# A change to a kernel

A Trainium2 kernel in raw Bass. Each change is traced through the code before it is run; then its result is given, and at the end why.

## The inputs

From the reference program:

~~~python
kernel_name = 'mk_perceiver_d1_seqx_r2_c8b27d'
~~~

The reference program's inputs, by name, type and shape:

~~~text
x: float32 [1, 512, 512]
ctx_1024: float32 [1, 8192, 512]
fside_BxSxS2_0: float32 [1, 512, 8192]
L0_xattn_Wq: float32 [512, 512]
L0_xattn_bq: float32 [512]
L0_xattn_Wk: float32 [512, 512]
L0_xattn_bk: float32 [512]
L0_xattn_Wv: float32 [512, 512]
L0_xattn_bv: float32 [512]
L0_xattn_beta_risk: float32 []
L0_xattn_beta_prio: float32 []
L0_xattn_beta_impl: float32 []
L0_attn_W_qkv: float32 [1536, 512]
L0_attn_b_qkv: float32 [1536]
L0_ffn_gate_w: float32 [8, 512]
L0_ffn_experts_gate_up: float32 [8, 1408, 512]
L0_ffn_experts_down: float32 [8, 512, 704]
L0_ffn_shared_gate_w: float32 [1408, 512]
L0_ffn_shared_up_w: float32 [1408, 512]
L0_ffn_shared_down_w: float32 [512, 1408]
L0_ffn_shared_expert_gate_w: float32 [1, 512]
~~~

## The kernel

This version passes the check below. Parts that the changes do not touch are left out, as marked.

~~~python
from contextlib import ExitStack
import concourse.bass as bass
from concourse import mybir
F32 = mybir.dt.float32
F32R = mybir.dt.float32r
ALU = mybir.AluOpType
ACT = mybir.ActivationFunctionType
AX_X = mybir.AxisListType.X
P = 128
D = 512
S = 512
T = 8192
KC = D // P
ST = S // P
CT = T // P
# ... lines 16 to 35 stand in the diff
        base = 16512
        def at(name, shape, dt, kb):
            return nc.alloc_sbuf_tensor_at(name, shape, dt, offset=base + int(kb * KB))
        def sem(name):
            return scope.enter_context(nc.semaphore(name))
        x = at("x", [P, ST, D], F32, 0)
        ident = at("ident", [P, P], F32, 8)
        ones = at("ones", [P, P], F32, 8.5)
        causal = at("causal", [P, P], F32, 9)
# ... lines 45 to 55 left out
        rinv = at("rinv", [P, ST], F32, 10.5)
        betas = at("betas", [P, 3], F32, 10.53125)
        lg = at("lg", [P, ST, E + 1], F32, 10.5625)
# ... lines 59 to 64 stand in the diff
        shift = at("shift", [P, S], F32, 30)
        ring1 = at("ring1", [P, U, 2, D], F32, 32)
        ring2 = at("ring2", [P, R2, 2, D], F32, 48)
# ... lines 68 to 71 left out
        p32 = at("p32", [P, 2, 2, S], F32, 32)
        p_hi = at("p_hi", [P, 2, 2, S], F32R, 40)
        p_lo = at("p_lo", [P, 2, 2, S], F32R, 64)
# ... lines 75 to 81 stand in the diff
        wk_lo = at("wk_lo", [P, KC, D], F32R, 100)
        wq = at("wq", [P, KC, D], F32, 116)
# ... lines 84 to 103 left out
        ln = at("ln", [P, ST, D], F32, 174)
# ... lines 105 to 109 left out
        kT = at("kT", [P, KC, S], F32, 20)
        v = at("v", [P, ST, D], F32, 32)
# ... lines 112 to 139 stand in the diff
        lnT_psum, lnT_ready = sem("lnT_psum"), sem("lnT_ready")
        wqhi_ready, wqlo_ready, wkhi_ready, wklo_ready = sem("wqhi_ready"), sem("wqlo_ready"), sem("wkhi_ready"), sem("wklo_ready")
        lnT_lo_ready, q_psum, q_ready, qlo_ready = sem("lnT_lo_ready"), sem("q_psum"), sem("q_ready"), sem("qlo_ready")
        qk_psum, qk_ready = sem("qk_psum"), sem("qk_ready")
        late_hi, late_lo, cT_lo_ready = sem("late_hi"), sem("late_lo"), sem("cT_lo_ready")
# ... lines 145 to 147 left out
        maxT_psum, diag_ready, maxb_psum, shift_ready = sem("maxT_psum"), sem("diag_ready"), sem("maxb_psum"), sem("shift_ready")
        shifted, exp_done, p_hi_ready, p_lo_ready, summed = sem("shifted"), sem("exp_done"), sem("p_hi_ready"), sem("p_lo_ready"), sem("summed")
        hi2_ready, lo2_ready, pv_done = sem("hi2_ready"), sem("lo2_ready"), sem("pv_done")
        sum_psum, cT_even, cT_odd, o_psum = sem("sum_psum"), sem("cT_even"), sem("cT_odd"), sem("o_psum")
        sum_read = sem("sum_read")
# ... lines 153 to 166 stand in the diff
            sp.dma_start(x[:, :, :], x_in.rearrange("(t p) d -> p t d", p=P)).then_inc(x_loaded, 16)
            sp.dma_start(wq[:, :, :], wq_in).then_inc(wq_loaded, 16)
            sp.dma_start(wk[:, :, :], wk_in).then_inc(wk_loaded, 16)
            for s in range(U):
                sp.dma_start(ring1[:, s, :, :], stream1[s]).then_inc(ring1_full[s], 16)
# ... lines 172 to 177 left out
            def refill2(first, last):
                with sp.Fori(first, last) as g:
                    for s in range(R2):
                        sp.wait_ge(lo2_ready, g * R2 + (s - R2 + 1))
                        sp.dma_start(ring2[:, s, :, :], ctx_in[g * R2 + s]).then_inc(ring2_full[s], 16)
            refill2(1, 4)
            sp.wait_ge(exp_done, 6)
            sp.dma_start(wqkv[:, :, :], wqkv_in).then_inc(wqkv_loaded, 16)
# ... lines 186 to 201 stand in the diff
            sp.wait_ge(out_stored, 16 * ST)
        @block.gpsimd
        def _(pool):
            steps = [0]
            def step(ins):
                steps[0] += 1
                ins.then_inc(pool_step, 1)
                pool.wait_ge(pool_step, steps[0])
            step(pool.memset(ident[:, :], 0.0))
            step(pool.affine_select(out=ident[:, :], in_=ident[:, :], compare_op=ALU.not_equal, fill=1.0,
                                    base=0, pattern=[[-1, P]], channel_multiplier=1))
            step(pool.memset(ones[:, :], 1.0))
            step(pool.memset(causal[:, :], 0.0))
            step(pool.affine_select(out=causal[:, :], in_=causal[:, :], compare_op=ALU.is_ge, fill=NEG,
                                    base=0, pattern=[[-1, P]], channel_multiplier=1))
            step(pool.memset(lower[:, :], 1.0))
            low = lower[:, :].rearrange("p (e j) -> p e j", j=E)
            pool.affine_select(out=low, in_=low, compare_op=ALU.is_gt, fill=0.0,
                               base=0, pattern=[[1, E], [-1, E]], channel_multiplier=0).then_inc(consts_ready, 1)
# ... lines 221 to 232 left out
            for k in range(KC):
                pool.wait_ge(late_hi, k + 1)
                pool.tensor_tensor(wqkv_lo[:, k, :], wqkv[:, k, :], wqkv_hi[:, k, :].bitcast(F32),
                                   ALU.subtract).then_inc(late_lo, 1)
            for k in range(0, KC, 2):
# ... lines 238 to 248 stand in the diff
            act.dma_start(betas[:, :], betas_in.to_broadcast([P, 3])).then_inc(small_loaded, 16)
            act.dma_start(gate[:, :, :], gate_in).then_inc(small_loaded, 16)
            act.dma_start(bv_b[:, :], bv_in.to_broadcast([P, D])).then_inc(small_loaded, 16)
# ... lines 252 to 254 left out
            def evacuate_lnT(n, i, st, to, bank):
                cut = slice(st * P, (st + 1) * P)
                act.wait_ge(lnT_psum, (n - 1) * ST + i + 1)
                turned = ps[:, bank + st, :].rearrange("p (k c) -> p k c", k=KC)
# ... lines 259 to 321 left out
            def evacuate_pT(n, i):
                w = (i + 1) * P
                act.wait_ge(pT_psum, n + 1)
                act.activation(pT[:, i, 0:w], ps[:, i, 0:w], ACT.Copy).then_inc(pT_ready, 1)
            for n, i in enumerate(DOWN):
                exponentials(n, i)
# ... lines 328 to 364 stand in the diff
            pe.sem_inc(pv_done, 2)
            pe.sem_inc(down_done, CREDIT)
            def turn_ln(n, i, st, src, bank):
                pe.wait_ge(ln_ready, (n - 1) * ST + i + 1)
                for k in range(KC):
                    mm = pe.transpose(ps[:, bank + st, k * P:(k + 1) * P], src[:, st, k * P:(k + 1) * P],
                                      ident[:, :])
                mm.then_inc(lnT_psum, 1)
            def product(bank, width, lhs, rhs, terms):
                for k in range(terms):
                    mm = pe.matmul(ps[:, bank, 0:width], lhs(k), rhs(k), start=(k == 0), stop=(k == terms - 1))
                return mm
            def split_product(bank, width, lhs, rhs, terms):
                for k in range(terms):
                    (lh, ll), (rh, rl) = lhs(k), rhs(k)
                    pe.matmul(ps[:, bank, 0:width], lh, rh, start=(k == 0), stop=False)
                    pe.matmul(ps[:, bank, 0:width], lh, rl, start=False, stop=False)
                    mm = pe.matmul(ps[:, bank, 0:width], ll, rh, start=False, stop=(k == terms - 1))
                return mm
            def both(hi, lo, k, a, b):
                return hi[:, k, a:b], lo[:, k, a:b]
# ... lines 386 to 493 left out
            def turn_probs(n, i):
                pe.wait_ge(probs_ready, n + 1)
                for k in range(i + 1):
                    mm = pe.transpose(ps[:, i, k * P:(k + 1) * P], probs[:, i, k * P:(k + 1) * P], ident[:, :])
# ... lines 498 to 506 left out
            for n, st in enumerate(DOWN):
                turn_ln(3, n, st, ln, 0)
            for n, st in enumerate(DOWN):
                pe.wait_ge(lnT_ready, 2 * ST + n + 1)
                for k in range(KC):
# ... lines 512 to 563 stand in the diff
            def step(ins):
                steps[0] += 1
                ins.then_inc(dve_step, 1)
                dve.wait_ge(dve_step, steps[0])
# ... lines 568 to 580 left out
            def low_lnT(n, i, st, hi, lo, bank):
                cut = slice(st * P, (st + 1) * P)
                dve.wait_ge(lnT_ready, (n - 1) * ST + i + 1)
                turned = ps[:, bank + st, :].rearrange("p (k c) -> p k c", k=KC)
# ... lines 585 to 713 left out
            ge = cmp_ge[:, :, :].rearrange("p t (e j) -> p t e j", j=E)
            dve.tensor_tensor(gt, other, own, ALU.is_gt)
            step(dve.tensor_tensor(ge, other, own, ALU.is_ge))
            step(dve.tensor_tensor(cmp_ge[:, :, :], cmp_ge[:, :, :],
# ... lines 718 to 772 stand in the diff
           L0_ffn_shared_down_w, L0_ffn_shared_expert_gate_w):
    import numpy as np
    import concourse.bacc as bacc
    from concourse.bass_utils import run_bass_kernel_spmd
    def rows(w):
        w = np.asarray(w)
        return w.reshape(w.shape[0] // P, P, w.shape[1]).transpose(1, 0, 2)
    def columns(b):
        return np.asarray(b).reshape(-1, P).T
    ctx = np.asarray(ctx_1024)[0].reshape(CT, P, KC, P)
# ... lines 783 to 795 stand in the diff
        "stream1": stream1,
        "ctx_in": ctx.reshape(CT // 2, 2, P, D).transpose(0, 2, 1, 3),
        "wq_in": rows(np.asarray(L0_xattn_Wq).T),
        "wk_in": rows(L0_xattn_Wk),
# ... lines 800 to 806 stand in the diff
        "betas_in": np.stack([np.asarray(L0_xattn_beta_risk), np.asarray(L0_xattn_beta_prio),
                              np.asarray(L0_xattn_beta_impl)]).reshape(1, 3),
    }
    given = {name: np.ascontiguousarray(a) for name, a in given.items()}
# ... lines 811 to 814 left out
    perceiver_layer(nc, out=result, **args)
    r = run_bass_kernel_spmd(nc, [given], core_ids=[0])
    return r.results[0]["result"].reshape(1, S, D)
~~~

## The check

Each version is built for the chip and then run in the instruction-level simulator with its race detector on. The run must end, and the outputs must be finite and agree with the reference within bounds. A version can fail by a data race, a semaphore race, a deadlock, NaN or inf, wrong values, a read of memory that it has not written, or a refusal by the build. The simulator fills memory that was never written with NaN and refuses most reads of bytes that still belong to an earlier tile.

## Change 1, to the kernel above

~~~diff
--- before.py
+++ after.py
@@ -16,20 +16,22 @@
 U = 4
 E = 8
 NI = 704
-GROUPS = E // 2 + 1
-GT = 2 * NI // P
-MIX = NI // P
-WB = 3 * (E // 2) + 1
+SH = 11
+ET = 6
+HALF = NI - (ET - 1) * P
+CAP = 256
+RAW = 6
+FAR = 1024.0
 EPS = 1e-5
 SCALE = float(D) ** -0.5
 NEG = -1.0e30
-WB_BANKS = (4, 6, 7)
-HL = 4
+HL = 3
 R2 = 4
 DOWN = tuple(reversed(range(ST)))
 SB = 4
-CREDIT = 4
-def perceiver_layer(nc, x_in, stream1, ctx_in, wq_in, wk_in, wv_in, wqkv_in, gate_in, ffn_in,
+CREDIT = 3
+def perceiver_layer(nc, x_in, stream1, ctx_in, wq_in, wk_in, wv_in, wqkv_in, gate_in, shared_in, full_in,
+                    half_up_in, half_down_in,
                     cols_in, bv_in, bqkv_in, betas_in, out):
     with ExitStack() as scope:
         KB = 1024
@@ -59,6 +61,9 @@
         ex = at("ex", [P, ST, E + 1], F32, 10.75)
         wn = at("wn", [P, ST, E + 1], F32, 11)
         rank = at("rank", [P, ST, E], F32, 11.25)
+        taken = at("taken", [P, ST, E], F32, 11.375)
+        zero16 = at("zero16", [P, P], mybir.dt.bfloat16, 11.5)
+        place = at("place", [P, ST, E + 1], F32, 11.75)
         qk_hi = at("qk_hi", [P, KC, S], F32R, 12)
         qk_lo = at("qk_lo", [P, KC, S], F32R, 20)
         runmax = at("runmax", [P, S], F32, 28)
@@ -75,7 +80,6 @@
         expsum = at("expsum", [P, 2, S], F32, 72)
         att = at("att", [P, CT, S], F32, 76)
         qb = at("qb", [P, S], F32, 204)
-        zero16 = at("zero16", [P, P], mybir.dt.bfloat16, 206)
         wq_hi = at("wq_hi", [P, KC, D], F32R, 76)
         wq_lo = at("wq_lo", [P, KC, D], F32R, 84)
         wk_hi = at("wk_hi", [P, KC, D], F32R, 92)
@@ -112,28 +116,47 @@
         probs = at("probs", [P, ST, S], F32, 40)
         pT = at("pT", [P, ST, S], F32, 48)
         bqkv_b = at("bqkv_b", [P, D], F32, 198)
-        raw = at("raw", [P, GT, 3, D], F32, 108)
         w_hi = at("w_hi", [P, HL, 3, D], F32R, 12)
-        w_lo = at("w_lo", [P, HL, 3, D], F32R, 36)
-        h_hi = at("h_hi", [P, 2, S], F32R, 60)
-        h_lo = at("h_lo", [P, 2, S], F32R, 64)
-        gated = at("gated", [P, 2, S], F32, 68)
-        hid32 = at("hid32", [P, 2, S], F32, 72)
-        ln3T = at("ln3T", [P, KC, S], F32, 60)
+        w_lo = at("w_lo", [P, HL, 3, D], F32R, 30)
+        h_hi = at("h_hi", [P, 2, S], F32R, 48)
+        h_lo = at("h_lo", [P, 2, S], F32R, 52)
+        gated = at("gated", [P, 2, S], F32, 56)
+        hid32 = at("hid32", [P, 2, S], F32, 60)
+        ln3T = at("ln3T", [P, KC, S], F32, 64)
+        raw = at("raw", [P, RAW, 3, D], F32, 72)
+        pick = at("pick", [P, E * ST, CAP], F32R, 108)
+        back = at("back", [P, 2, S], F32R, 140)
+        t_hi = at("t_hi", [P, ST, D], F32R, 144)
+        t_lo = at("t_lo", [P, ST, D], F32R, 152)
+        y32 = at("y32", [P, 2, D], F32, 160)
+        y_hi = at("y_hi", [P, 2, D], F32R, 164)
+        y_lo = at("y_lo", [P, 2, D], F32R, 168)
+        wb = at("wb", [P, S], F32, 172)
         l_hi = at("l_hi", [P, KC, S], F32R, 182)
         l_lo = at("l_lo", [P, KC, S], F32R, 190)
-        wb = at("wb", [P, WB, S], F32, 76)
-        wT_hi = at("wT_hi", [P, S], F32R, 102)
-        wT_lo = at("wT_lo", [P, S], F32R, 104)
-        sel = at("sel", [P, WB, P], F32R, 198)
-        cmp_gt = at("cmp_gt", [P, ST, E * E], F32, 72)
-        cmp_ge = at("cmp_ge", [P, ST, E * E], F32, 73)
+        xg_hi = at("xg_hi", [P, 2, KC, CAP], F32R, 182)
+        xg_lo = at("xg_lo", [P, 2, KC, CAP], F32R, 190)
+        sel_shared = at("sel_shared", [P, P], F32R, 198)
+        sel_all = at("sel_all", [P, P], F32R, 198.5)
+        own_places = at("own_places", [P, S], F32R, 199)
+        before = at("before", [P, P], F32, 202.5)
+        pT_hi = at("pT_hi", [P, S], F32R, 203)
+        pT_lo = at("pT_lo", [P, S], F32R, 205)
+        cmp_gt = at("cmp_gt", [P, ST, E * E], F32, 64)
+        cmp_ge = at("cmp_ge", [P, ST, E * E], F32, 65)
+        up_half = at("up_half", [HALF, CAP], F32, 64)
+        w_parts = at("w_parts", [P, ST * E, 2], F32R, 66)
+        w_slot = at("w_slot", [P, E * 2], F32, 66.25)
+        most = at("most", [P, 1], F32, 66.375)
+        flag = at("flag", [P, 1], mybir.dt.int32, 66.4375)
+        slot_col = at("slot_col", [P, 2], F32, 66.5)
+        slot_row = at("slot_row", [P, CAP], F32, 67)
         ps = scope.enter_context(nc.psum_tensor("ps", [P, 8, 512], F32))
         x_loaded, wq_loaded, wk_loaded, small_loaded = sem("x_loaded"), sem("wq_loaded"), sem("wk_loaded"), sem("small_loaded")
         wv_loaded, wqkv_loaded, bqkv_loaded, out_stored = sem("wv_loaded"), sem("wqkv_loaded"), sem("bqkv_loaded"), sem("out_stored")
         ring1_full = [sem(f"ring1_full{s}") for s in range(U)]
         ring2_full = [sem(f"ring2_full{s}") for s in range(R2)]
-        raw_full = [sem(f"raw_full{s}") for s in range(GT)]
+        raw_full = [sem(f"raw_full{s}") for s in range(RAW)]
         pool_step, dve_step = sem("pool_step"), sem("dve_step")
         consts_ready = sem("consts_ready")
         var_ready, std_ready, ln_ready = sem("var_ready"), sem("std_ready"), sem("ln_ready")
@@ -153,14 +176,17 @@
         qkv_psum, qk2_ready, v_ready = sem("qkv_psum"), sem("qk2_ready"), sem("v_ready")
         sc_psum, nbias_ready, probs_ready, pT_psum, pT_ready, y_psum = sem("sc_psum"), sem("nbias_ready"), sem("probs_ready"), sem("pT_psum"), sem("pT_ready"), sem("y_psum")
         split3_ready, logit_psum, logit_ready, gexp_ready, wn_ready = sem("split3_ready"), sem("logit_psum"), sem("logit_ready"), sem("gexp_ready"), sem("wn_ready")
-        wT_psum, wT_ready, wb_psum, wb_even, wb_odd = sem("wT_psum"), sem("wT_ready"), sem("wb_psum"), sem("wb_even"), sem("wb_odd")
+        taken_ready, place_psum, place_ready, turned_psum, turned_ready = sem("taken_ready"), sem("place_psum"), sem("place_ready"), sem("turned_psum"), sem("turned_ready")
+        iota_ready, flag_ready, wb_psum, wb_ready = sem("iota_ready"), sem("flag_ready"), sem("wb_psum"), sem("wb_ready")
+        t_hi_ready, t_lo_ready, pick_ready = sem("t_hi_ready"), sem("t_lo_ready"), sem("pick_ready")
+        gather_hi_psum, gather_lo_psum, xg_hi_ready, xg_lo_ready = sem("gather_hi_psum"), sem("gather_lo_psum"), sem("xg_hi_ready"), sem("xg_lo_ready")
+        w_slot_psum, w_slot_ready, place_b_psum, back_ready, own_ready = sem("w_slot_psum"), sem("w_slot_ready"), sem("place_b_psum"), sem("back_ready"), sem("own_ready")
+        y32_ready, y_hi_ready, y_lo_ready, scatter_psum, added = sem("y32_ready"), sem("y_hi_ready"), sem("y_lo_ready"), sem("scatter_psum"), sem("added")
         whi_ready, wlo_ready, g_psum, u_psum = sem("whi_ready"), sem("wlo_ready"), sem("g_psum"), sem("u_psum")
         silu_done, prod_done, hid_done, hhi_ready, h_ready, down_done = sem("silu_done"), sem("prod_done"), sem("hid_done"), sem("hhi_ready"), sem("h_ready"), sem("down_done")
         y_ready = sem("y_ready")
-        def split_reuse(j):
-            return 3 if j < 3 else 7 if j == 3 else HL
-        def pair_reuse(j):
-            return 1 if j == 0 else 3 if j == 1 else 2
+        def first_tile(e):
+            return e * ET + SH
         block = scope.enter_context(nc.Block())
         @block.sync
         def _(sp):
@@ -186,16 +212,26 @@
             sp.wait_ge(exp_done, 8)
             sp.dma_start(wv[:, :, :], wv_in).then_inc(wv_loaded, 16)
             refill2(4, CT // 2 // R2)
-            sp.wait_ge(o_psum, ST)
-            for j in (8, 9, 10):
-                sp.dma_start(raw[:, j, :, :], ffn_in[j]).then_inc(raw_full[j], 16)
-            sp.wait_ge(qkv_psum, ST + 2 * KC)
-            for j in range(8):
-                sp.dma_start(raw[:, j, :, :], ffn_in[j]).then_inc(raw_full[j], 16)
-            with sp.Fori(1, GROUPS) as g:
-                for j in range(GT):
-                    sp.wait_ge(wlo_ready, g * GT + (j - GT + 1))
-                    sp.dma_start(raw[:, j, :, :], ffn_in[g * GT + j]).then_inc(raw_full[j], 16)
+            sp.wait_ge(late_lo, KC + 2)
+            sp.wait_ge(sum_psum, 1)
+            for n in range(SH):
+                if n >= RAW:
+                    sp.wait_ge(wlo_ready, n - RAW + 1)
+                sp.dma_start(raw[:, n % RAW, :, :], shared_in[n]).then_inc(raw_full[n % RAW], 16)
+            def experts(number):
+                with sp.Fori(0, E) as e:
+                    for j in range(ET):
+                        slot = (SH + j) % RAW
+                        sp.wait_ge(wlo_ready, e * ET + (first_tile(number * E) + j - RAW + 1))
+                        if j < ET - 1:
+                            sp.dma_start(raw[:, slot, :, :], full_in[e * (ET - 1) + j]).then_inc(raw_full[slot], 16)
+                        else:
+                            sp.dma_start(raw[:, slot, 0, :], half_up_in[e]).then_inc(raw_full[slot], 16)
+                            sp.dma_start(raw[0:HALF, slot, 1, :], half_down_in[e]).then_inc(raw_full[slot], 16)
+            experts(0)
+            sp.wait_ge(flag_ready, 1)
+            with sp.If(sp.value_load(flag[0:1, 0:1], min_val=0, max_val=1) > 0):
+                experts(1)
             for st in range(ST):
                 sp.wait_ge(y_ready, st + 1)
                 sp.dma_start(out[st * P:(st + 1) * P, :], x[:, st, :]).then_inc(out_stored, 16)
@@ -238,11 +274,34 @@
                 pool.wait_ge(late_hi, KC + k // 2 + 1)
                 pool.tensor_tensor(wv_lo[:, k:k + 2, :], wv[:, k:k + 2, :], wv_hi[:, k:k + 2, :].bitcast(F32),
                                    ALU.subtract).then_inc(late_lo, 1)
-            with pool.Fori(0, GROUPS) as g:
-                for j in range(GT):
-                    pool.wait_ge(whi_ready, g * GT + (j + 1))
-                    pool.tensor_tensor(w_lo[:, j % HL, :, :], raw[:, j, :, :], w_hi[:, j % HL, :, :].bitcast(F32),
-                                       ALU.subtract).then_inc(wlo_ready, 1)
+            pool.wait_ge(logit_psum, 1)
+            pool.wait_ge(split3_ready, ST)
+            pool.iota(slot_row[:, :], pattern=[[1, CAP]], base=0, channel_multiplier=0,
+                      allow_small_or_imprecise_dtypes=True).then_inc(iota_ready, 1)
+            pool.iota(slot_col[:, :], pattern=[[P, 2]], base=0, channel_multiplier=1,
+                      allow_small_or_imprecise_dtypes=True).then_inc(iota_ready, 1)
+            def low_parts(n, slot, w_slot_):
+                pool.wait_ge(whi_ready, n + 1)
+                pool.tensor_tensor(w_lo[:, w_slot_, :, :], raw[:, slot, :, :], w_hi[:, w_slot_, :, :].bitcast(F32),
+                                   ALU.subtract).then_inc(wlo_ready, 1)
+            def experts(number):
+                with pool.Fori(0, E) as e:
+                    for j in range(ET):
+                        if j < ET - 1:
+                            low_parts(e * ET + (first_tile(number * E) + j), (SH + j) % RAW, (SH + j) % HL)
+                            continue
+                        slot, w = (SH + j) % RAW, (SH + j) % HL
+                        pool.wait_ge(whi_ready, e * ET + (first_tile(number * E) + j + 1))
+                        pool.tensor_tensor(w_lo[:, w, 0, :], raw[:, slot, 0, :], w_hi[:, w, 0, :].bitcast(F32),
+                                           ALU.subtract)
+                        pool.tensor_tensor(w_lo[0:HALF, w, 1, :], raw[0:HALF, slot, 1, :],
+                                           w_hi[0:HALF, w, 1, :].bitcast(F32), ALU.subtract).then_inc(wlo_ready, 1)
+            for n in range(SH):
+                low_parts(n, n % RAW, n % HL)
+            experts(0)
+            pool.wait_ge(flag_ready, 1)
+            with pool.If(pool.value_load(flag[0:1, 0:1], min_val=0, max_val=1) > 0):
+                experts(1)
         @block.scalar
         def _(act):
             act.dma_start(cols[:, 0:16], cols_in).then_inc(small_loaded, 16)
@@ -328,37 +387,94 @@
                 if n >= 1:
                     evacuate_pT(n - 1, DOWN[n - 1])
             evacuate_pT(ST - 1, DOWN[ST - 1])
-            def high_parts(g, j):
-                act.wait_ge(down_done, g * GT + (j - split_reuse(j) + 1 + CREDIT))
-                act.wait_ge(raw_full[j], g * 16 + 16)
-                act.activation(w_hi[:, j % HL, :, :], raw[:, j, :, :], ACT.Copy).then_inc(whi_ready, 1)
-            def silu(g, j):
-                act.wait_ge(g_psum, g * GT + (j + 1))
-                act.wait_ge(prod_done, g * GT + (j - pair_reuse(j) + 1 + CREDIT))
-                act.activation(gated[:, j % 2, :], ps[:, j % 2, :], ACT.Silu).then_inc(silu_done, 1)
-            def group(g, last):
-                for j in range(GT):
-                    silu(g, j)
-                    if j + 2 < GT:
-                        high_parts(g, j + 2)
-                    elif not last:
-                        high_parts(g + 1, j + 2 - GT)
+            def high_parts(n, k, fill, half=False):
+                slot, w = k % RAW, k % HL
+                act.wait_ge(down_done, n + (1 - HL + CREDIT))
+                act.wait_ge(raw_full[slot], fill)
+                if half:
+                    act.activation(w_hi[:, w, 0, :], raw[:, slot, 0, :], ACT.Copy)
+                    act.activation(w_hi[0:HALF, w, 1, :], raw[0:HALF, slot, 1, :], ACT.Copy).then_inc(whi_ready, 1)
+                else:
+                    act.activation(w_hi[:, w, :, :], raw[:, slot, :, :], ACT.Copy).then_inc(whi_ready, 1)
+            def shared_high(n):
+                if n < SH:
+                    high_parts(n, n, 16 * (n // RAW + 1))
+            def expert_high(e, j):
+                e, j = e + j // ET, j % ET
+                shared = len([n for n in range(SH) if n % RAW == (SH + j) % RAW])
+                half = j == ET - 1
+                high_parts(e * ET + (SH + j), SH + j, (e * 32 + (shared * 16 + 32)) if half else (e * 16 + (shared * 16 + 16)), half)
+            def silu(n, k, width, half=False):
+                act.wait_ge(g_psum, n + 1)
+                act.wait_ge(prod_done, n + (1 - 2 + CREDIT))
+                p = k % 2
+                if half:
+                    act.activation(up_half[:, :], ps[HALF:2 * HALF, p, 0:width], ACT.Copy)
+                    act.activation(gated[0:HALF, p, 0:width], ps[0:HALF, p, 0:width], ACT.Silu).then_inc(silu_done, 1)
+                else:
+                    act.activation(gated[:, p, 0:width], ps[:, p, 0:width], ACT.Silu).then_inc(silu_done, 1)
+            def gathered(e, slot, banks):
+                act.wait_ge(gather_hi_psum, e + 1)
+                act.activation(xg_hi[:, slot, :, :].rearrange("p k c -> p (k c)"),
+                               ps[:, banks:banks + 2, :].rearrange("p a b -> p (a b)"), ACT.Copy).then_inc(xg_hi_ready, 1)
+            def weigh(e, index):
+                act.wait_ge(down_done, e * ET + (SH + ET + CREDIT))
+                act.wait_ge(w_slot_ready, index)
+                for s in range(2):
+                    col = w_slot[:, bass.ds(e_local(e, index) * 2 + s, 1)]
+                    act.activation(y32[:, s, :], ps[:, 2 + s, :], ACT.Copy, scale=col).then_inc(y32_ready, 1)
+                act.wait_ge(y32_ready, e * 2 + 2)
+                act.activation(y_hi[:, :, :], y32[:, :, :], ACT.Copy).then_inc(y_hi_ready, 1)
+            def e_local(e, index):
+                return e - (index - 1) * E
+            def expert(e, slot, index, first=False, last=False):
+                k = SH + slot * ET
+                for j in range(ET):
+                    if j == 0 and not first:
+                        weigh(e - 1, index)
+                    silu(e * ET + (SH + j), k + j, CAP, j == ET - 1)
+                    if not (last and j + 2 >= ET):
+                        expert_high(e, j + 2)
+                    if j == 2 and not last:
+                        gathered(e + 1, 1 - slot, 4)
+                if last:
+                    weigh(e, index)
+            def experts(number):
+                base = number * E
+                gathered(base, 0, 0)
+                if number:
+                    expert_high(base, 0)
+                    expert_high(base, 1)
+                expert(base, 0, number + 1, first=True)
+                expert(base + 1, 1, number + 1)
+                with act.Fori(1, E // 2 - 1) as h:
+                    for slot in range(2):
+                        expert(h * 2 + (base + slot), slot, number + 1)
+                expert(base + E - 2, 0, number + 1)
+                expert(base + E - 1, 1, number + 1, last=True)
             for n, st in enumerate(DOWN):
                 root(3, n, st)
             act.wait_ge(y_psum, ST)
-            high_parts(0, 0)
+            shared_high(0)
             for n, st in enumerate(DOWN):
                 evacuate_lnT(3, n, st, ln3T, 0)
-            high_parts(0, 1)
+            shared_high(1)
             act.wait_ge(logit_ready, 1)
             act.activation(ex[:, :, 0:E], lg[:, :, 0:E], ACT.Exp).then_inc(gexp_ready, 1)
             act.activation(ex[:, :, E], lg[:, :, E], ACT.Exp, scale=-1.0).then_inc(gexp_ready, 1)
-            for m in range(0, WB, 2):
-                act.wait_ge(wb_psum, m + 1)
-                act.activation(wb[:, m, :], ps[:, WB_BANKS[m % 3], :], ACT.Copy).then_inc(wb_even, 1)
-            with act.Fori(0, GROUPS - 1) as g:
-                group(g, False)
-            group(GROUPS - 1, True)
+            act.activation(t_hi[:, :, :], ln[:, :, :], ACT.Copy).then_inc(t_hi_ready, 1)
+            act.wait_ge(wb_psum, 1)
+            act.activation(wb[:, :], ps[:, 7, :], ACT.Copy).then_inc(wb_ready, 1)
+            for n in range(SH):
+                silu(n, n, S)
+                if n + 2 < SH:
+                    shared_high(n + 2)
+                else:
+                    expert_high(0, n + 2 - SH)
+            experts(0)
+            act.wait_ge(flag_ready, 1)
+            with act.If(act.value_load(flag[0:1, 0:1], min_val=0, max_val=1) > 0):
+                experts(1)
         @block.tensor
         def _(pe):
             pe.sem_inc(s_psum, 2)
@@ -512,52 +628,149 @@
                     mm = pe.matmul(ps[:, 4, 16 * st:16 * st + E + 1], ln3T[:, k, st * P:(st + 1) * P], gate[:, k, :],
                                    start=(k == 0), stop=(k == KC - 1))
             mm.then_inc(logit_psum, 1)
-            def up(g, j):
-                n = g * GT
-                pe.wait_ge(whi_ready, n + (j + 1))
-                pe.wait_ge(wlo_ready, n + (j + 1))
-                pe.wait_ge(prod_done, n + (j - pair_reuse(j) + 1 + CREDIT))
-                for part, bank, done in ((0, j % 2, g_psum), (1, 2 + j % 2, u_psum)):
-                    for k in range(KC):
-                        hi, lo = (w[:, j % HL, part, k * P:(k + 1) * P] for w in (w_hi, w_lo))
-                        pe.matmul(ps[:, bank, :], hi, l_hi[:, k, :], start=(k == 0), stop=False)
-                        pe.matmul(ps[:, bank, :], hi, l_lo[:, k, :], start=False, stop=False)
-                        mm = pe.matmul(ps[:, bank, :], lo, l_hi[:, k, :], start=False, stop=(k == KC - 1))
-                    mm.then_inc(done, 1)
-            def down(g, j):
-                pe.wait_ge(h_ready, g * GT + (j + 1))
+            def wait_split(n):
+                pe.wait_ge(whi_ready, n + 1)
+                pe.wait_ge(wlo_ready, n + 1)
+                pe.wait_ge(prod_done, n + (1 - 2 + CREDIT))
+            def up_shared(n):
+                wait_split(n)
+                for part, bank, done in ((0, n % 2, g_psum), (1, 2 + n % 2, u_psum)):
+                    split_product(bank, S, lambda k: tuple(w[:, n % HL, part, k * P:(k + 1) * P] for w in (w_hi, w_lo)),
+                                  lambda k: both(l_hi, l_lo, k, 0, S), KC).then_inc(done, 1)
+            def down_shared(n):
+                pe.wait_ge(h_ready, n + 1)
                 for st in range(ST):
-                    hi, lo = (h[:, j % 2, st * P:(st + 1) * P] for h in (h_hi, h_lo))
+                    hi, lo = (h[:, n % 2, st * P:(st + 1) * P] for h in (h_hi, h_lo))
                     for a, b in ((hi, w_hi), (hi, w_lo), (lo, w_hi)):
-                        mm = pe.matmul(ps[:, 4 + st, :], a, b[:, j % HL, 2, :], start=False, stop=False,
+                        mm = pe.matmul(ps[:, 4 + st, :], a, b[:, n % HL, 2, :], start=False, stop=(n == SH - 1),
                                        skip_group_check=True)
                 mm.then_inc(down_done, 1)
+            def up(e, j, slot):
+                n, k = e * ET + (SH + j), SH + slot * ET + j
+                wait_split(n)
+                for part in range(1 if j == ET - 1 else 2):
+                    out_ = ps[:, k % 2, part * CAP:(part + 1) * CAP]
+                    for c in range(KC):
+                        hi, lo = (w[:, k % HL, part, c * P:(c + 1) * P] for w in (w_hi, w_lo))
+                        pe.matmul(out_, hi, xg_hi[:, slot, c, :], start=(c == 0), stop=False)
+                        pe.matmul(out_, hi, xg_lo[:, slot, c, :], start=False, stop=False)
+                        mm = pe.matmul(out_, lo, xg_hi[:, slot, c, :], start=False, stop=(c == KC - 1))
+                mm.then_inc(g_psum, 1)
+            def down(e, j, slot):
+                n, k = e * ET + (SH + j), SH + slot * ET + j
+                rows_ = HALF if j == ET - 1 else P
+                part = 1 if j == ET - 1 else 2
+                pe.wait_ge(h_ready, n + 1)
+                for s in range(2):
+                    hi, lo = (h[0:rows_, k % 2, s * P:(s + 1) * P] for h in (h_hi, h_lo))
+                    for t, (a, b) in enumerate(((hi, w_hi), (hi, w_lo), (lo, w_hi))):
+                        mm = pe.matmul(ps[:, 2 + s, :], a, b[0:rows_, k % HL, part, :], start=(j == 0 and t == 0),
+                                       stop=(j == ET - 1 and t == 2))
+                mm.then_inc(down_done, 1)
+            def gather(e, e_pick, banks):
+                for part, bank, done in ((t_hi, banks, gather_hi_psum), (t_lo, banks + 2, gather_lo_psum)):
+                    for k in range(KC):
+                        for st in range(ST):
+                            mm = pe.matmul(ps[:, bank + k // 2, (k % 2) * CAP:(k % 2 + 1) * CAP],
+                                           part[:, st, k * P:(k + 1) * P],
+                                           pick[:, bass.ds(e_pick * ST + st, 1), :].rearrange("p a c -> p (a c)"),
+                                           start=(st == 0), stop=(st == ST - 1))
+                    mm.then_inc(done, 1)
+            def spread_place(e):
+                pe.wait_ge(own_ready, e + 1)
+                pe.matmul(ps[:, 4, :], sel_all[0:E + 1, :], own_places[0:E + 1, :], start=True,
+                          stop=True).then_inc(place_b_psum, 1)
+            def scatter(e):
+                pe.wait_ge(back_ready, e + 1)
+                pe.wait_ge(y_hi_ready, e + 1)
+                pe.wait_ge(y_lo_ready, e + 1)
+                for st in range(ST):
+                    for s in range(2):
+                        for part in (y_hi, y_lo):
+                            mm = pe.matmul(ps[:, 4 + st, :], back[:, s, st * P:(st + 1) * P], part[:, s, :],
+                                           start=(s == 0 and part is y_hi), stop=(s == 1 and part is y_lo))
+                    mm.then_inc(scatter_psum, 1)
+            def turn_places(number):
+                pe.wait_ge(place_ready, number + 1)
+                for st in range(ST):
+                    mm = pe.matmul(ps[0:E + 1, 6, st * P:(st + 1) * P], place[:, st, :], ident[:, :],
+                                   start=True, stop=True)
+                mm.then_inc(turned_psum, 1)
+            def weights_to_slots():
+                for e in range(E):
+                    for s in range(2):
+                        c = (2 * e + s) * 2
+                        for st in range(ST):
+                            mm = pe.matmul(ps[:, 4, c:c + 2], pick[:, e * ST + st, s * P:(s + 1) * P],
+                                           w_parts[:, st * E + e, :], start=(st == 0), stop=(st == ST - 1))
+                mm.then_inc(w_slot_psum, 1)
+            def expert(e, local, slot, first=False, last=False):
+                pe.wait_ge(xg_hi_ready, e + 1)
+                pe.wait_ge(xg_lo_ready, e + 1)
+                if not first:
+                    spread_place(e - 1)
+                up(e, 0, slot)
+                up(e, 1, slot)
+                if first:
+                    pe.wait_ge(added, (e + 1) * ST)
+                    weights_to_slots()
+                else:
+                    scatter(e - 1)
+                    pe.wait_ge(y32_ready, e * 2)
+                down(e, 0, slot)
+                up(e, 2, slot)
+                down(e, 1, slot)
+                if not last:
+                    if first:
+                        pe.wait_ge(w_slot_ready, e // E + 1)
+                    pe.wait_ge(added, (e + 1) * ST)
+                    gather(e + 1, local + 1, 4)
+                for j in range(3, ET):
+                    up(e, j, slot)
+                    down(e, j - 1, slot)
+                down(e, ET - 1, slot)
+                if last:
+                    spread_place(e)
+                    scatter(e)
+            def experts(number):
+                base = number * E
+                pe.wait_ge(pick_ready, number + 1)
+                gather(base, 0, 0)
+                expert(base, 0, 0, first=True)
+                expert(base + 1, 1, 1)
+                with pe.Fori(1, E // 2 - 1) as h:
+                    for slot in range(2):
+                        expert(h * 2 + (base + slot), h * 2 + slot, slot)
+                expert(base + E - 2, E - 2, 0)
+                expert(base + E - 1, E - 1, 1, last=True)
             pe.wait_ge(split3_ready, KC)
-            up(0, 0)
-            pe.wait_ge(wn_ready, 1)
-            for st in range(ST):
-                mm = pe.matmul(ps[0:E + 1, 5, st * P:(st + 1) * P], wn[:, st, :], ident[:, :], start=True, stop=True)
-            mm.then_inc(wT_psum, 1)
-            pe.wait_ge(wT_ready, 1)
-            for m in range(WB):
-                if m >= 3:
-                    pe.wait_ge(*((wb_odd, (m - 3) // 2 + 1) if m % 2 == 0 else (wb_even, (m - 3) // 2 + 1)))
-                bank = ps[:, WB_BANKS[m % 3], :]
-                pe.matmul(bank, sel[0:E + 1, m, :], wT_hi[0:E + 1, :], start=True, stop=False)
-                pe.matmul(bank, sel[0:E + 1, m, :], wT_lo[0:E + 1, :], start=False, stop=True).then_inc(wb_psum, 1)
-            pe.wait_ge(wb_even, (WB + 1) // 2)
-            pe.wait_ge(wb_odd, WB // 2)
+            up_shared(0)
+            pe.wait_ge(taken_ready, 1)
+            for st in range(ST):
+                for q in range(st + 1):
+                    pe.matmul(ps[:, 5, st * E:(st + 1) * E], before[:, :] if q == st else ones[:, :], taken[:, q, :],
+                              start=(q == 0), stop=(q == st))
+            for q in range(ST):
+                mm = pe.matmul(ps[:, 5, ST * E:(ST + 1) * E], ones[:, :], taken[:, q, :],
+                               start=(q == 0), stop=(q == ST - 1))
+            mm.then_inc(place_psum, 1)
+            turn_places(0)
+            pe.wait_ge(turned_ready, 1)
+            pe.matmul(ps[:, 7, :], sel_shared[0:E + 1, :], pT_hi[0:E + 1, :], start=True, stop=False)
+            pe.matmul(ps[:, 7, :], sel_shared[0:E + 1, :], pT_lo[0:E + 1, :], start=False, stop=True).then_inc(wb_psum, 1)
+            pe.wait_ge(wb_ready, 1)
+            pe.wait_ge(flag_ready, 1)
             open_sums()
-            def group(g, last):
-                for j in range(GT):
-                    if j + 1 < GT:
-                        up(g, j + 1)
-                    elif not last:
-                        up(g + 1, 0)
-                    down(g, j)
-            with pe.Fori(0, GROUPS - 1) as g:
-                group(g, False)
-            group(GROUPS - 1, True)
+            for n in range(SH):
+                if n + 1 < SH:
+                    up_shared(n + 1)
+                down_shared(n)
+            pe.wait_ge(prod_done, SH + CREDIT)
+            experts(0)
+            pe.wait_ge(flag_ready, 1)
+            with pe.If(pe.value_load(flag[0:1, 0:1], min_val=0, max_val=1) > 0):
+                turn_places(1)
+                experts(1)
         @block.vector
         def _(dve):
             steps = [0]
@@ -718,55 +931,135 @@
                                    lower[:, :].unsqueeze(1).to_broadcast([P, ST, E * E]), ALU.mult))
             step(dve.tensor_tensor(cmp_gt[:, :, :], cmp_gt[:, :, :], cmp_ge[:, :, :], ALU.max))
             step(dve.tensor_reduce(rank[:, :, :], gt, AX_X, ALU.add))
+            dve.tensor_scalar(before[:, :], causal[:, :], -1.0, None, ALU.is_lt)
+            step(dve.tensor_scalar(taken[:, :, :], rank[:, :, :], 2.0, None, ALU.is_lt))
+            dve.sem_inc(taken_ready, 1)
             dve.wait_ge(gexp_ready, 2)
             step(dve.tensor_reduce(rowsum[:, :], ex[:, :, 0:E], AX_X, ALU.add))
             step(dve.reciprocal(rinv[:, :], rowsum[:, :]))
-            dve.tensor_scalar(ex[:, :, E], ex[:, :, E], 1.0, None, ALU.add)
-            step(dve.scalar_tensor_tensor(out=wn[:, :, 0:E], in0=rank[:, :, :], scalar=2.0, in1=ex[:, :, 0:E],
-                                          op0=ALU.is_lt, op1=ALU.mult))
-            dve.reciprocal(wn[:, :, E], ex[:, :, E])
-            step(dve.tensor_tensor(wn[:, :, 0:E], wn[:, :, 0:E], rinv[:, :].unsqueeze(2).to_broadcast([P, ST, E]),
+            step(dve.tensor_scalar(ex[:, :, E], ex[:, :, E], 1.0, None, ALU.add))
+            dve.wait_ge(place_psum, 1)
+            step(dve.scalar_tensor_tensor(out=place[:, :, 0:E], in0=ps[:, 5, 0:ST * E].rearrange("p (t e) -> p t e", e=E),
+                                          scalar=FAR, in1=taken[:, :, :], op0=ALU.subtract, op1=ALU.mult))
+            dve.reciprocal(place[:, :, E], ex[:, :, E])
+            step(dve.tensor_scalar(place[:, :, 0:E], place[:, :, 0:E], FAR, None, ALU.add))
+            dve.sem_inc(place_ready, 1)
+            dve.tensor_copy(sel_all[:, :], ones[:, :])
+            step(dve.tensor_copy(sel_shared[0:E + 1, :], ident[0:E + 1, E:E + 1].to_broadcast([E + 1, P])))
+            def turned_places(number):
+                dve.wait_ge(turned_psum, number + 1)
+                step(dve.tensor_copy(pT_hi[0:E + 1, :], ps[0:E + 1, 6, :]))
+                dve.tensor_tensor(pT_lo[0:E + 1, :], ps[0:E + 1, 6, :], pT_hi[0:E + 1, :].bitcast(F32),
+                                  ALU.subtract).then_inc(turned_ready, 1)
+            turned_places(0)
+            step(dve.tensor_reduce(most[:, :], ps[:, 5, ST * E:(ST + 1) * E], AX_X, ALU.max))
+            dve.tensor_scalar(flag[:, :], most[:, :], float(CAP), None, ALU.is_gt).then_inc(flag_ready, 1)
+            step(dve.tensor_tensor(wn[:, :, 0:E], ex[:, :, 0:E], rinv[:, :].unsqueeze(2).to_broadcast([P, ST, E]),
                                    ALU.mult))
-            dve.sem_inc(wn_ready, 1)
-            unit = ident[0:E + 1, 0:E + 1]
-            pairs = sel[0:E + 1, 0:WB - 1, :].rearrange("p (g a) c -> p g a c", a=3)
-            for par in range(2):
-                col = unit[:, par:E:2].unsqueeze(2)
-                dve.tensor_copy(pairs[:, :, 2 * par, :], col.to_broadcast([E + 1, E // 2, P]))
-                ins = dve.tensor_copy(pairs[:, :, 1, par * 64:par * 64 + 64], col.to_broadcast([E + 1, E // 2, 64]))
-            step(dve.tensor_copy(sel[0:E + 1, WB - 1, :], unit[:, E:E + 1].to_broadcast([E + 1, P])))
-            dve.wait_ge(wT_psum, 1)
-            step(dve.tensor_copy(wT_hi[0:E + 1, :], ps[0:E + 1, 5, :]))
-            dve.tensor_tensor(wT_lo[0:E + 1, :], ps[0:E + 1, 5, :], wT_hi[0:E + 1, :].bitcast(F32),
-                              ALU.subtract).then_inc(wT_ready, 1)
-            for m in range(1, WB, 2):
-                dve.wait_ge(wb_psum, m + 1)
-                dve.tensor_copy(wb[:, m, :], ps[:, WB_BANKS[m % 3], :]).then_inc(wb_odd, 1)
-            dve.wait_ge(wb_even, (WB + 1) // 2)
-            dve.wait_ge(wb_odd, WB // 2)
-            def hidden(g, j, weight):
-                n = g * GT
-                dve.wait_ge(silu_done, n + (j + 1))
-                dve.wait_ge(u_psum, n + (j + 1))
-                dve.wait_ge(down_done, n + (j - pair_reuse(j) + 1 + CREDIT))
-                dve.tensor_tensor(hid32[:, j % 2, :], gated[:, j % 2, :], ps[:, 2 + j % 2, :],
-                                  ALU.mult).then_inc(prod_done, 1)
-                dve.wait_ge(prod_done, n + (j + 1 + CREDIT))
-                dve.tensor_tensor(hid32[:, j % 2, :], hid32[:, j % 2, :], weight, ALU.mult).then_inc(hid_done, 1)
-                dve.wait_ge(hid_done, n + (j + 1))
-                dve.tensor_copy(h_hi[:, j % 2, :], hid32[:, j % 2, :]).then_inc(hhi_ready, 1)
-                dve.wait_ge(hhi_ready, n + (j + 1))
-                dve.tensor_tensor(h_lo[:, j % 2, :], hid32[:, j % 2, :], h_hi[:, j % 2, :].bitcast(F32),
+            flat = wn[:, :, 0:E]
+            parts = w_parts[:, :, :].rearrange("p (t e) c -> p t e c", e=E)
+            step(dve.tensor_copy(parts[:, :, :, 0], flat))
+            step(dve.tensor_tensor(parts[:, :, :, 1], flat, parts[:, :, :, 0].bitcast(F32), ALU.subtract))
+            dve.wait_ge(wb_ready, 1)
+            dve.wait_ge(iota_ready, 2)
+            def picks(c):
+                e, st = c // ST, c % ST
+                return dve.tensor_scalar(pick[:, c, :], slot_row[:, :], place[:, st, e:e + 1], None, ALU.is_equal)
+            def hidden(n, k, up_rows_, width, rows_, weight=None):
+                p = k % 2
+                dve.wait_ge(silu_done, n + 1)
+                if weight is not None:
+                    dve.wait_ge(u_psum, n + 1)
+                dve.wait_ge(down_done, n + (1 - 2 + CREDIT))
+                h = hid32[0:rows_, p, 0:width]
+                dve.tensor_tensor(h, gated[0:rows_, p, 0:width], up_rows_, ALU.mult).then_inc(prod_done, 1)
+                dve.wait_ge(prod_done, n + (1 + CREDIT))
+                if weight is not None:
+                    step(dve.tensor_tensor(h, h, weight, ALU.mult))
+                dve.tensor_copy(h_hi[0:rows_, p, 0:width], h).then_inc(hhi_ready, 1)
+                dve.wait_ge(hhi_ready, n + 1)
+                dve.tensor_tensor(h_lo[0:rows_, p, 0:width], h, h_hi[0:rows_, p, 0:width].bitcast(F32),
                                   ALU.subtract).then_inc(h_ready, 1)
-            with dve.Fori(0, GROUPS - 1) as g:
-                for j in range(GT):
-                    kind = 0 if j < MIX else 1 if j == MIX else 2
-                    hidden(g, j, wb[:, g * 3 + kind, :])
-            for j in range(GT):
-                hidden(GROUPS - 1, j, wb[:, WB - 1, :])
-            dve.wait_ge(down_done, GROUPS * GT + CREDIT)
-            for st in range(ST):
-                dve.tensor_tensor(x[:, st, :], x[:, st, :], ps[:, 4 + st, :], ALU.add).then_inc(y_ready, 1)
+            for n in range(SH):
+                hidden(n, n, ps[:, 2 + n % 2, :], S, P, wb[:, :])
+                for c in range(3 * n, min(3 * n + 3, E * ST)):
+                    last_pick = picks(c)
+                if n == 0:
+                    dve.wait_ge(t_hi_ready, 1)
+                    dve.tensor_tensor(t_lo[:, :, :], ln[:, :, :], t_hi[:, :, :].bitcast(F32),
+                                      ALU.subtract).then_inc(t_lo_ready, 1)
+            last_pick.then_inc(pick_ready, 1)
+            dve.wait_ge(pick_ready, 1)
+            def gathered(e, slot, banks):
+                dve.wait_ge(gather_lo_psum, e + 1)
+                dve.tensor_copy(xg_lo[:, slot, :, :].rearrange("p k c -> p (k c)"),
+                                ps[:, banks + 2:banks + 4, :].rearrange("p a b -> p (a b)")).then_inc(xg_lo_ready, 1)
+            def own_row(e_local):
+                dve.tensor_tensor(own_places[0:E + 1, :], pT_hi[0:E + 1, :].bitcast(F32),
+                                  ident[0:E + 1, bass.ds(e_local, 1)].to_broadcast([E + 1, S]),
+                                  ALU.mult).then_inc(own_ready, 1)
+            def way_back(e):
+                dve.wait_ge(place_b_psum, e + 1)
+                for s in range(2):
+                    ins = dve.tensor_scalar(back[:, s, :], ps[:, 4, :], slot_col[:, s:s + 1], None, ALU.is_equal)
+                ins.then_inc(back_ready, 1)
+            def low_output(e):
+                dve.wait_ge(y_hi_ready, e + 1)
+                dve.tensor_tensor(y_lo[:, :, :], y32[:, :, :], y_hi[:, :, :].bitcast(F32),
+                                  ALU.subtract).then_inc(y_lo_ready, 1)
+            def add_output(e):
+                for st in range(ST):
+                    dve.wait_ge(scatter_psum, e * ST + (st + 1))
+                    dve.wait_ge(added, e * ST + (st + 1))
+                    dve.tensor_tensor(x[:, st, :], x[:, st, :], ps[:, 4 + st, :], ALU.add).then_inc(added, 1)
+            def expert(e, local, slot, first=False, last=False):
+                k = SH + slot * ET
+                if not first:
+                    way_back(e - 1)
+                    low_output(e - 1)
+                own_row(local)
+                for j in range(ET):
+                    p, rows_ = (k + j) % 2, HALF if j == ET - 1 else P
+                    u = up_half[:, :] if j == ET - 1 else ps[:, p, CAP:2 * CAP]
+                    hidden(e * ET + (SH + j), k + j, u, CAP, rows_)
+                    if j == 1:
+                        if first:
+                            dve.wait_ge(w_slot_psum, e // E + 1)
+                            pairs = ps[:, 4, 0:4 * E].rearrange("p (c t) -> p c t", t=2)
+                            dve.tensor_reduce(w_slot[:, :], pairs, AX_X, ALU.add).then_inc(w_slot_ready, 1)
+                        else:
+                            add_output(e - 1)
+                    if j == 2 and not last:
+                        gathered(e + 1, 1 - slot, 4)
+                if last:
+                    way_back(e)
+                    low_output(e)
+                    add_output(e)
+            def experts(number):
+                base = number * E
+                gathered(base, 0, 0)
+                expert(base, 0, 0, first=True)
+                expert(base + 1, 1, 1)
+                with dve.Fori(1, E // 2 - 1) as h:
+                    for slot in range(2):
+                        expert(h * 2 + (base + slot), h * 2 + slot, slot)
+                expert(base + E - 2, E - 2, 0)
+                expert(base + E - 1, E - 1, 1, last=True)
+                dve.wait_ge(added, (base + E + 1) * ST)
+            dve.wait_ge(down_done, SH + CREDIT)
+            for st in range(ST):
+                dve.tensor_tensor(x[:, st, :], x[:, st, :], ps[:, 4 + st, :], ALU.add).then_inc(added, 1)
+            experts(0)
+            with dve.If(dve.value_load(flag[0:1, 0:1], min_val=0, max_val=1) > 0):
+                step(dve.tensor_scalar(place[:, :, 0:E], place[:, :, 0:E], -float(CAP), None, ALU.add))
+                dve.sem_inc(place_ready, 1)
+                turned_places(1)
+                for c in range(E * ST):
+                    last_pick = picks(c)
+                last_pick.then_inc(pick_ready, 1)
+                dve.wait_ge(pick_ready, 2)
+                experts(1)
+            dve.sem_inc(y_ready, ST)
 def kernel(x, ctx_1024, fside_BxSxS2_0, L0_xattn_Wq, L0_xattn_bq, L0_xattn_Wk, L0_xattn_bk, L0_xattn_Wv, L0_xattn_bv,
            L0_xattn_beta_risk, L0_xattn_beta_prio, L0_xattn_beta_impl, L0_attn_W_qkv, L0_attn_b_qkv, L0_ffn_gate_w,
            L0_ffn_experts_gate_up, L0_ffn_experts_down, L0_ffn_shared_gate_w, L0_ffn_shared_up_w,
@@ -783,13 +1076,14 @@
     fside = np.asarray(fside_BxSxS2_0)[0]
     stream1 = np.stack([ctx.transpose(0, 3, 2, 1).reshape(CT, P, D), fside.T.reshape(CT, P, S)], axis=2)
     gu = np.asarray(L0_ffn_experts_gate_up)
-    gate_rows = np.concatenate([gu[:, :NI].reshape(-1, D), np.asarray(L0_ffn_shared_gate_w)])
-    up_rows = np.concatenate([gu[:, NI:].reshape(-1, D), np.asarray(L0_ffn_shared_up_w)])
-    down_rows = np.concatenate([np.asarray(L0_ffn_experts_down).transpose(0, 2, 1).reshape(-1, D),
-                                np.asarray(L0_ffn_shared_down_w).T])
-    tiles = GROUPS * GT
-    def turned(w):
-        return w.reshape(tiles, P, KC, P).transpose(0, 3, 2, 1).reshape(tiles, P, D)
+    dn = np.asarray(L0_ffn_experts_down).transpose(0, 2, 1)
+    whole = (ET - 1) * P
+    def turned(w, n=P):
+        t = w.reshape(-1, n, KC, P)
+        return t.transpose(0, 3, 2, 1).reshape(t.shape[0], P, KC * n)
+    def tiles(gate_rows, up_rows, down_rows):
+        return np.stack([turned(gate_rows), turned(up_rows), down_rows.reshape(-1, P, D)], axis=2)
+    half_up = np.concatenate([gu[:, whole:NI], gu[:, NI + whole:]], axis=1)
     b_qkv = np.asarray(L0_attn_b_qkv)
     given = {
         "x_in": np.asarray(x)[0],
@@ -800,7 +1094,11 @@
         "wv_in": rows(np.asarray(L0_xattn_Wv).T),
         "wqkv_in": rows(np.asarray(L0_attn_W_qkv).T),
         "gate_in": rows(np.concatenate([np.asarray(L0_ffn_gate_w), np.asarray(L0_ffn_shared_expert_gate_w)]).T),
-        "ffn_in": np.stack([turned(gate_rows), turned(up_rows), down_rows.reshape(tiles, P, D)], axis=2),
+        "shared_in": tiles(np.asarray(L0_ffn_shared_gate_w), np.asarray(L0_ffn_shared_up_w),
+                           np.asarray(L0_ffn_shared_down_w).T),
+        "full_in": tiles(gu[:, :whole], gu[:, NI:NI + whole], dn[:, :whole]),
+        "half_up_in": turned(half_up),
+        "half_down_in": dn[:, whole:],
         "cols_in": np.concatenate([columns(L0_xattn_bq), columns(L0_xattn_bk), columns(b_qkv[:2 * D])], axis=1),
         "bv_in": np.asarray(L0_xattn_bv).reshape(1, D),
         "bqkv_in": b_qkv[2 * D:].reshape(1, D),
~~~

### Trace

1. The diff, hunk by hunk.
 - Constants: `SH`=11, `ET`=6, `HALF`=704-640=64, `CAP`=256, `RAW`=6, `HL` and `CREDIT` 4→3.
 - SBUF map: `taken`, `zero16` (moved from 206), `place`, all of 12..108, `pick`, `back`, `t_*`, `y*`, `xg_*` over `l_*`, and small buffers inside `ln3T`.
 - Semaphores: the new list; `raw_full` has 6 entries.
 - SP: earlier raw loads, an expert loop, an If on `flag`.
 - Pool: iotas, `low_parts`, half tiles.
 - ACT: `high_parts`, `silu`, `gathered`, `weigh`.
 - PE: places, gather, up/down, scatter; banks 0-7.
 - DVE: places, picks, `hidden`, `way_back`, `add_output`, round two.
 - Host: `shared_in`, `full_in`, `half_up_in`, `half_down_in`.

2. Map in KiB: `taken` 11.375-11.5, `zero16` 11.5-11.75, `place` 144 bytes to 11.89; `w_hi` 12-30, `w_lo` 30-48, `h_hi/h_lo` 48-56, `gated` 56-60, `hid32` 60-64, `ln3T` 64-72, `raw` 72-108, `pick` 108-140, then neighbours edge to edge to `wb` 172-174. `ln` 174-182 stays whole for `t_hi`/`t_lo`. `pT_lo` ends at 207: 16512+211968=228480, below 229376. `pT_lo` covers the old `zero16`, which moved. The writer of `zero16` is in left-out lines.

3. Can raw loads at 72-108 hit live bytes? `att` starts at 76, 2 KiB per tile; `wqkv` loads after `exp_done, 6` and `wv` after 8. Their offsets are not printed. SP now waits `late_lo, KC + 2`, which counts every Pool subtract reading `wqkv` and `wv`, each after its ACT part, and `sum_psum, 1` for `expsum` at 72-76. Nothing printed contradicts this.

4. `ln3T` overlays: `cmp_*` 64-66, `w_parts` 66, `slot_row` 67. Pool's iota waits `logit_psum, 1` and `split3_ready, ST`; DVE compares after the logits; PE has finished `ln3T` then. `up_half` overwrites `cmp_gt` only in experts, after `taken` was derived.

5. Credits: up n waits `prod_done` n+2 = CREDIT+(n-1), so product n-2 is done. `high_parts` waits `down_done` n+1 = CREDIT+(n-2), so down n-3 is done: three slots. `hidden` waits n+2, down n-2: two slots. Since 6 divides by 2, 3 and 6, `k` and `n` agree on every slot.

6. Raw fills: shared tiles put two fills in slots 0-4 and one in slot 5. Expert j=0 uses slot 5: wait 16+16+16e. j=5 uses slot 4, two DMAs: 32+32+32e. Round two continues with global e. The Trainium skill says an intermediate count tells nothing; these waits take the full sum, and a refill waits for `wlo_ready`, so fills do not overlap.

7. Places. `causal` is NEG where j>p, so `before` is 1 there and the matmul yields an exclusive prefix. (prefix-1024)*taken+1024 gives 1024 for untaken tokens; minus 256 in round two leaves 768, no match. 512 tokens need at most two rounds. The unsemaphored `dve.reciprocal(place[:, :, E]...)` precedes a waited step; the skill says VectorE is strict FIFO, and `place_ready` follows. Banks 5, 6 and 7 are read out before `open_sums()`, by `flag_ready`, `turned_ready` and `wb_ready`.

8. Does PE read `t_lo` without waiting `t_lo_ready`? `pick_ready` comes from the last pick (c=31, n=10), behind `t_lo` on DVE's queue, and DVE waited `t_hi_ready`. `w_parts` also precedes. Closed. Picks: 3 per n for n=0..9, 2 at n=10: 32.

9. `xg_hi/xg_lo` overwrite `l_hi/l_lo`: the writes wait for gather semaphores; matmuls finish in program order, so every shared up is done. Gather into banks 0-3 waits `prod_done, SH + CREDIT`. The ups then wait both `xg` semaphores.

10. Expert 0: `weights_to_slots` writes bank 4 columns 0-31 after `added` 4. DVE reduces pairs to 16 values; PE waits `w_slot_ready` before gathering expert 1 into banks 4-7. Each `start` clears the bank's bits, but groups in one bank run one after another and none is resumed.

11. Middle trip, e=3 (h=1, slot 1). PE: `xg` waits 4, `spread_place(2)` on `own_ready` 3, up 0, up 1, `scatter(2)`, `y32_ready` 6, down 0. ACT: `weigh(2)` waits `down_done` 2*6+11+6+3=32 = 3+11+18, all of expert 2, then silu. DVE: `way_back(2)`, `low_output(2)`, `own_row(3)`, hidden. Is there a cycle? Up 1 needs `whi` of (3,1), issued by ACT at j=5 of expert 2 after down (2,4), which precedes. Scatter needs only `weigh(2)` and the two DVE calls, already issuable. `expert_high(3,3)` at ACT j=1 needs down (3,0), fed by hidden (3,0). The gather for 4 needs `added` 16, produced at DVE j==1: 4+12=16. No cycle.

12. Overwrites: `own_places` is rewritten after `place_b_psum`; `back` after the previous `add_output`; `y32` after downs that imply the prior `low_output`; `y_hi` after a scatter that PE issued before those downs. Bank 2/3 reuse waits `y32_ready`.

13. Last expert, e=7: no `added` wait before `spread_place(7)` writes bank 4. Down (7,5) waits `h_ready` of the final hidden, behind `add_output(6)` on DVE. Closed. Final `added` wait is (0+8+1)*4=36 = 4+32, before `y_ready`.

14. Half tile: host rows are 64 gate then 64 up. ACT copies `ps[64:128]` to `up_half[0:64]`, start partitions 64 and 0, multiples of 32; DVE then reads both SBUF inputs at partition 0. `u_psum` is waited only with a weight, so its absence in experts does not stall. ACT's first, unsignalled copy is ahead of `silu_done` in FIFO. Pool's unsignalled half subtract is on cores that each take instructions in order and all must signal the second. Contraction rows 0:64 match `half_down_in`.

15. DVE operands: at most one PSUM tensor input in `place`, products and adds. Pool touches SBUF only. ACT's scale is a [P,1] pointer. Bank p: ACT reads the gate half before `silu_done`, DVE reads the up half after it, the next up waits `prod_done`.

16. The If: every engine waits `flag_ready` or, on DVE, wrote `flag` itself ahead of later waited steps; bytes at 66.4375 are not reused. Round two starts on PE at `place_ready` 2, issued after DVE's whole first round, so bank 6 and `pick` are free. `step` counts skipped there have no later step.

17. Weighing: no fault survives. The riskiest new access is the raw loading into 72-108 during attention, held by `late_lo, KC + 2` and `sum_psum, 1`; next is the bank 4 rewrite by `spread_place`, held by `h_ready` and the `xg` waits. A pass is forecast, with residual doubt over hidden buffers at 72-108 and 206-207.

Verdict before the run: it passes the check (chance of passing: 77 in 100).

### Result

The version passed the check.

## Why change 1 passed

A near version failed with a data race:

~~~text
PsumBankConflict: PSUM bank conflict (core 0): PE WRITE(ps) and the earlier DVE READ(ps) both use PSUM bank 5, partitions 0-31, and nothing orders them: the earlier instruction is DVE instruction #401 and engine PE is only synchronized with DVE instructions through #400.
Prior Instruction I-6857 : DVE TensorReduce out=[dt.float32@most_156_set:[[1, 128], [1, 1]]] in=[dt.float32@ps_set+2592:[[4096, 128], [1, 8]]] op=AluOpType.max axis=AxisListType.X  update:S[dve_step]++1
[cut]
~~~

From that version to this one:

~~~diff
--- before.py
+++ after.py
@@ -760,4 +760,5 @@
             pe.matmul(ps[:, 7, :], sel_shared[0:E + 1, :], pT_lo[0:E + 1, :], start=False, stop=True).then_inc(wb_psum, 1)
             pe.wait_ge(wb_ready, 1)
+            pe.wait_ge(flag_ready, 1)
             open_sums()
             for n in range(SH):
~~~

The easiest place to break is PSUM bank 5. PE writes the expert counts there (`ps[:, 5, ST * E:(ST + 1) * E]`), DVE reads them late with `dve.tensor_reduce(most[:, :], ps[:, 5, ST * E:(ST + 1) * E], AX_X, ALU.max)`, and PE later takes banks 4 to 7 again for the shared sums, opened by `open_sums()`, whose body is not printed.

PE's earlier waits do not cover that read. `turned_ready` is raised inside `turned_places(0)`, before the reduce is issued, and `wb_ready` comes from ACT's copy of bank 7, which does not depend on the reduce.

The line that holds is `pe.wait_ge(flag_ready, 1)` before `open_sums()`: `flag_ready` is raised by the `tensor_scalar` that follows the reduce, and the reduce sits in `step`, which waits on its own completion first.

The near version lacks just that line. Its message names the `TensorReduce` into `most` as the earlier DVE read, instruction #401, with PE synchronized only through #400. That fits `turned_ready` as the last DVE increment PE had seen. The PE write is likely a matmul of `open_sums()`; its instruction is cut. The rule, from the message and the PSUM skill page: accesses by two engines to one bank and quadrant must be ordered.

On a chip. No chip run of this version is shown, and a pass in the simulator leaves that open.

The trace in hindsight. The forecast was right. Step 7 decided it: banks 5, 6 and 7 "are read out before `open_sums()`, by `flag_ready`, `turned_ready` and `wb_ready`", which names the guard, though step 17 ranks other places as riskiest.

Step 12 holds in "`back` after the previous `add_output`": within expert e, `way_back(e - 1)` precedes `add_output(e - 1)`, but the previous one is `add_output(e - 2)`, which stands before that rewrite on DVE's queue and waits for the scatter that read `back`.

Step 3 rested on left-out offsets and step 2 on the unseen writer of `zero16`; the pass settles both for the checker only. Step 7 also relied on `open_sums()`, whose body is not printed.

To carry over. When a PSUM bank is handed from a small result to a new accumulation, find its last reader on every engine and check that the writer waits on a semaphore raised after that read, not one raised earlier on the same queue.
